# A change to a kernel

A Trainium2 kernel in raw Bass. Each change is traced through the code before it is run; then its result is given, and at the end why.

## The inputs

From the reference program:

~~~python
kernel_name = 'mk_adj_resnorm_d4_adj_r2_0249e4'
~~~

The reference program's inputs, by name, type and shape:

~~~text
x: float32 [8, 1024, 128]
adj: float32 [1024, 1024]
L0_gnn_weight: float32 [128, 128]
L0_gnn_bias: float32 [128]
L1_gnn_q: float32 [128, 128]
L1_gnn_k: float32 [128, 128]
L1_gnn_v: float32 [128, 128]
L2_gnn_g_w: float32 [257]
L2_gnn_g_b: float32 []
L2_gnn_weight: float32 [128, 128]
L2_gnn_bias: float32 [128]
L3_gnn_weight: float32 [3, 1, 128, 128]
L3_gnn_bias: float32 [1, 1, 128]
~~~

## The kernel

This version passes the check below. Parts that the changes do not touch are left out, as marked.

~~~python
import concourse.bass as bass
from concourse import mybir
from contextlib import ExitStack
import numpy as np
F32 = mybir.dt.float32
F16 = mybir.dt.float16
U32 = mybir.dt.uint32
ALU = mybir.AluOpType
ACT = mybir.ActivationFunctionType
AX = mybir.AxisListType
B, N, D = 8, 1024, 128
P = 128
C = N // P
HALF = 512
EPS = 1e-5
NORM_FLOOR = 1e-12
MIN_MAX = 1e-30
POW2_MASK = 0x7F800000
X_UP = 16.0
# ... lines 20 to 36 stand in the diff
V_CHUNKS = 5
# ... lines 38 to 40 left out
class Count:
    def __init__(self, eng, sem, b, per):
        self.eng, self.sem, self.base, self.per, self.n = eng, sem, b * per, per, 0
    def mark(self, ins):
        ins.then_inc(self.sem, 1)
        self.n += 1
    def wait(self):
        self.eng.wait_ge(self.sem, self.base + self.n)
    def link(self, ins):
        self.mark(ins)
        self.wait()
    def end(self):
        assert self.n == self.per, (self.n, self.per)
class Stage:
    def __init__(self, x3, xq, gr, pq, u, outb, acc):
        self.x3, self.xq, self.gr, self.pq, self.u, self.outb, self.acc = x3, xq, gr, pq, u, outb, acc
def adj_resnorm(nc, x, adj, w0, b0, q, k, v, gw, gb, w2, b2, w3, b3, out):
    ctx = ExitStack()
    with ctx:
        def sb(name, shape, dt=F32):
            return ctx.enter_context(nc.sbuf_tensor(name, shape, dt))
# ... lines 62 to 65 left out
        adjT = sb("adjT", [P, C, N])
        a_hi = sb("a_hi", [P, C, N], F16)
        a_lo = sb("a_lo", [P, C, N], F16)
        lap = sb("lap", [P, 2, C, N], F16)
        adj_rows = lap[:].rearrange("p a c n -> p (a c n)").bitcast(F32).rearrange("p (c n) -> p c n", c=C)
        ident = sb("ident", [P, P])
        ident_up = sb("ident_up", [P, P], F16)
        ones = sb("ones", [P, P])
        w2_sb = sb("w2_sb", [P, D])
        w0s, ms, vs, w2s = (sb(n_, [P, 2, D], F16) for n_ in ("w0s", "ms", "vs", "w2s"))
        w3s = sb("w3s", [P, 3, 2, D], F16)
        wjp = sb("wjp", [P, 4])
        b0_bc, b2_bc, b3_bc, wj_bc, wi_bc = (sb(n_, [P, D]) for n_ in ("b0_bc", "b2_bc", "b3_bc", "wj_bc", "wi_bc"))
        wr_gb = sb("wr_gb", [P, 2])
# ... lines 80 to 86 stand in the diff
        yT = sb("yT", [P, 2, N], F16)
        x1 = sb("x1", [P, C, D])
        x1T = sb("x1T", [P, 2, N], F16)
        gr = sb("gr", [P, 2, N], F16)
# ... lines 91 to 96 left out
        w0_sb, q_sb, k_sb, v_sb, qT, kT, m_sb = (x2[:, j] for j in range(7))
# ... lines 98 to 101 left out
        tmp = sb("tmp", [P, C, D])
# ... lines 103 to 106 left out
        w3_sb, w3c = x3[:, 0:3], x3[:, 3:6]
        xq = sb("xq", [P, 2, N], F16)
        pq = sb("pq", [P, C, D])
        u = sb("u", [P, C, D])
        outb = sb("outb", [P, C, D])
        stats = sb("stats", [P, 5, C, 2, 3])
        pair = sb("pair", [P, C, 2])
        minus_half = sb("minus_half", [P, C])
# ... lines 115 to 123 stand in the diff
        m7 = ps("m7", [P, HALF])
        r2 = av[:].rearrange("p a n -> p (a n)")[:, 0:N]
        def cd(ap):
# ... lines 127 to 134 stand in the diff
                 "xx_mm xb_c xb_ok y2_mm y2_hi y2_lo rr_mm p2_mm l2_c x3t_mm x3t_hi x3t_lo "
                 "r_mm r_hi r_lo p_mm p_cp u_mm u_ok t_mm q_ok q_hi q_lo o_mm fa f_c stored").split()
        names += [f"ln{k_}{end}" for k_ in range(4) for end in ("", "_r", "_v", "_a")]
        S = {n_: sem(n_) for n_ in names}
        adj_in = [sem(f"adj_in{c}") for c in range(C)]
        block = ctx.enter_context(nc.Block())
        def half(h):
            return slice(h * HALF, (h + 1) * HALF)
        def chunk(c):
            return slice(c * P, (c + 1) * P)
        def half_chunks(h):
            return slice(h * C // 2, (h + 1) * C // 2)
        def is_first(i, n):
            return isinstance(i, int) and i == n
# ... lines 149 to 158 left out
        def _(sp):
            sp.dma_start(x0[:], x_v[0]).then_inc(S["x_in"], 16)
# ... lines 161 to 171 stand in the diff
                    sp.wait_ge(S["e0"], i + 1)
                    sp.dma_start(x0[:], x_v[i + 1]).then_inc(S["x_in"], 16)
                if last:
                    sp.wait_ge(S["ln3_a"], i - 1)
                    sp.dma_start(out_v[i - 2], outb[:]).then_inc(S["stored"], 16)
# ... lines 177 to 185 left out
        def _(pool):
            nc.gpsimd.memset(ident[:], 0.0).then_inc(S["ident_ok"], 1)
            pool.wait_ge(S["ident_ok"], 1)
            nc.gpsimd.affine_select(out=ident[:], in_=ident[:], compare_op=ALU.not_equal, fill=1.0, base=0,
                                    pattern=[[-1, P]], channel_multiplier=1).then_inc(S["ident_ok"], 1)
            nc.gpsimd.memset(minus_half[:], -0.5).then_inc(S["ident_ok"], 1)
            pool.wait_ge(S["ident_ok"], 3)
# ... lines 193 to 199 stand in the diff
                    return
                if prev:
# ... lines 202 to 213 stand in the diff
                    norm_root(1, i)
# ... lines 215 to 218 left out
            norm_root(2, B - 1)
# ... lines 220 to 226 stand in the diff
        def _(act):
            for dst, src in ((q_sb, q), (k_sb, k)):
                act.dma_start(dst, src).then_inc(S["wq_in"], 16)
            for dst, src in ((w0_sb, w0), (v_sb, v), (w2_sb[:], w2)):
                act.dma_start(dst, src).then_inc(S["w_in"], 16)
            act.dma_start(w3_sb, w3.rearrange("k o c d -> c (k o) d")).then_inc(S["w_in"], 16)
            def copy(dst, src, scale=1.0, **more):
                return nc.scalar.activation(dst, src, ACT.Copy, scale=scale, **more)
            def x0_hi(b):
                act.wait_ge(S["x_st"], 5 * (b + 1))
                copy(x0s[:, 0], x0[:], xinv[:]).then_inc(S["x_hi"], 1)
            x0_hi(0)
            for c in range(C):
# ... lines 240 to 255 stand in the diff
                l_.then_inc(S[f"ln{k_}_a"], 1)
# ... lines 257 to 262 left out
            def y2_hi(b, h):
                act.wait_ge(S["y2_mm"], 2 * b + h + 1)
                copy(yT[:, 0, half(h)], r1[:, half(h)] if is_first(b, B - 1) else m7[:], Y2_DOWN).then_inc(S["y2_hi"], 1)
            def x3t_hi(z, b, h):
                act.wait_ge(S["x3t_mm"], 2 * b + h + 1)
# ... lines 268 to 277 stand in the diff
                    act.wait_ge(S["u_mm"], b + 1)
                copy(cd(z.xq[:, 0])[:, half_chunks(h)], z.pq[:, half_chunks(h)]).then_inc(S["q_hi"], 1)
            def body(i, nxt, cur, prev, last):
# ... lines 281 to 285 left out
                def y0_half(h):
                    act.wait_ge(S["y0_mm"], 2 * (i + 1) + h + 1)
                    if prev and h == 0:
                        act.wait_ge(S["p2_mm"], i)
                    copy(yT[:, 0, half(h)], m7[:] if is_first(i, 0) else r1[:, half(h)], Y0_DOWN).then_inc(S["y0_hi"], 1)
# ... lines 291 to 296 left out
                if cur:
                    for t in range(C):
# ... lines 299 to 302 left out
                        nc.scalar.activation(att[:, s], (r1, r0)[t % 2][:], ACT.Tanh, scale=c_tanh).then_inc(S["th"], 1)
                        act.wait_ge(S["th"], t8 + t + 1)
                        nc.scalar.activation(att[:, s], att[:, s], ACT.Exp, scale=TANH_CAP).then_inc(S["ex"], 1)
                        if t >= 1:
# ... lines 307 to 327 stand in the diff
                    act.wait_ge(S["y0_mm"], 2 * (i + 1))
# ... lines 329 to 344 stand in the diff
                    for h in range(2):
                        x3t_hi(z_all, i - 1, h)
                    for h in range(2):
# ... lines 348 to 355 stand in the diff
                if prev:
                    q_hi(z_all, i - 1, 0)
                if nxt:
                    norm(0, i + 1, x1, V_CHUNKS)
# ... lines 360 to 367 stand in the diff
                    norm(1, i, x2, V_CHUNKS)
                if nxt:
# ... lines 370 to 374 left out
                    for h in range(2):
                        act.wait_ge(S["v_mm"], 2 * (i + 1) + h + 1)
                        if cur and h == 0:
                            act.wait_ge(S["av_mm"], C * (i + 1))
# ... lines 379 to 386 stand in the diff
            norm(1, B - 1, x2, V_CHUNKS)
# ... lines 388 to 406 left out
            for h in range(2):
                r_hi(z_end, B - 1, h)
            p_copy(z_end, B - 1)
            for h in range(2):
# ... lines 411 to 417 stand in the diff
                l_.then_inc(S["ln3_a"], 1)
        @block.vector
        def _(dve):
            tt = nc.vector.tensor_tensor
            ts = nc.vector.tensor_scalar
            stt = nc.vector.scalar_tensor_tensor
            def row(ap, n=C):
                return ap.unsqueeze(1).to_broadcast([P, n, D])
            def chunk_stats(k_, src, chunks=range(C)):
                for j in chunks:
                    l_ = nc.vector.bn_stats(stats[:, k_, j].rearrange("p a k -> p (a k)"), src[:, j])
                return l_
# ... lines 430 to 458 stand in the diff
                l_.then_inc(S[f"ln{k_}_v"], 1)
            nc.vector.memset(ones[:], 1.0)
# ... lines 461 to 485 left out
            dve.wait_ge(S["qk_t"], 1)
            nc.vector.tensor_copy(qT, m7[:, 0:P])
            nc.vector.tensor_copy(kT, m7[:, P:2 * P]).then_inc(S["qk_c"], 1)
# ... lines 489 to 504 stand in the diff
                ch.link(ts(wjp[:, 1:2].bitcast(U32), wjp[:, 1:2].bitcast(U32), POW2_MASK, None, ALU.bitwise_and))
                ts(wjp[:, 3:4], wjp[:, 1:2], 1.0 / (X_UP * SJ_UP), None, ALU.mult)
                ch.link(nc.vector.reciprocal(wjp[:, 2:3], wjp[:, 1:2]))
# ... lines 508 to 557 stand in the diff
            def y2_lo(b, h):
                src = r1[:, half(h)] if is_first(b, B - 1) else m7[:]
                split_lo(yT[:, 1, half(h)], src, Y2_DOWN, yT[:, 0, half(h)], "y2", 2 * b + h + 1)
# ... lines 561 to 583 left out
            def l2_end(ch, z, b):
                dve.wait_ge(S["p2_mm"], b + 1)
                ch.link(stt(z.x3[:], cd(z.acc[:]), c_l2, z.x3[:], ALU.mult, ALU.add))
                ch.end()
# ... lines 588 to 597 stand in the diff
                dve.wait_ge(S["p_cp"], b + 1)
                stt(z.pq[:, hc], cd(z.acc[:])[:, hc], 2.0 * Q_DOWN / LAP_UP, z.pq[:, hc],
                    ALU.mult, ALU.add).then_inc(S["q_ok"], 1)
            def q_lo(z, b, h):
                hc = half_chunks(h)
                dve.wait_ge(S["q_hi"], 2 * b + h + 1)
                tt(cd(z.xq[:, 1])[:, hc], z.pq[:, hc], cd(z.xq[:, 0])[:, hc], ALU.subtract).then_inc(S["q_lo"], 1)
            def end_sum(b, h):
                hc = half_chunks(h)
# ... lines 607 to 638 left out
            def body(i, nxt, cur, prev, last):
# ... lines 640 to 652 left out
                def y0_half(h):
                    split_lo(yT[:, 1, half(h)], m7[:] if is_first(i, 0) else r1[:, half(h)], Y0_DOWN, yT[:, 0, half(h)], "y0", 2 * (i + 1) + h + 1)
# ... lines 655 to 679 left out
                if cur:
                    for t in range(1, C):
# ... lines 682 to 687 left out
                        if t == 3 and last:
# ... lines 689 to 712 stand in the diff
                    return
# ... lines 714 to 734 left out
                if prev:
# ... lines 736 to 743 stand in the diff
                    ch.link(ts(c_y, c_y0[:], c_w0, None, ALU.mult))
                    def y_half(h):
# ... lines 746 to 759 stand in the diff
                if nxt:
                    ch.link(y_half(1))
# ... lines 762 to 775 left out
                    ln_stats(1, i, x2)
# ... lines 777 to 786 stand in the diff
                        l_ = stt(x1[:, j], x1[:, j], small[:, 4, ROOT, j:j + 1], x0[:, j], ALU.mult, ALU.add)
# ... lines 788 to 790 left out
                if cur and nxt and not prev:
                    ln_arg(1, i)
# ... lines 793 to 801 stand in the diff
                    ln_shift(0, i + 1)
                    ln_norm(0, i + 1, x1)
# ... lines 804 to 807 left out
# ... lines 808 to 822 stand in the diff
# ... lines 823 to 829 left out
                if nxt:
                    for h in range(2):
                        hc = half_chunks(h)
# ... lines 833 to 840 stand in the diff
# ... lines 841 to 908 left out
            def end_part(h, first, end):
                hc = slice(first, end)
                dve.wait_ge(S["o_mm"], 2 * B - 1 + h)
                stt(z.u[:, hc], cd((r1[:], r2)[h])[:, hc], c_o, z.u[:, hc], ALU.mult, ALU.add).then_inc(S["fa"], 1)
                dve.wait_ge(S["fa"], 2 * B - 1 + h)
# ... lines 914 to 925 stand in the diff
                            ALU.mult, ALU.add)
# ... lines 927 to 932 left out
        def _(pe):
            mm = nc.tensor.matmul
# ... lines 935 to 941 left out
            nc.tensor.transpose(m7[:, P:2 * P], k_sb, ident[:]).then_inc(S["qk_t"], 1)
            def split_product(dst, s_hi, s_lo, m_hi, m_lo, start, stop):
                mm(dst, s_hi, m_hi, start=start, stop=False, skip_group_check=True)
                mm(dst, s_hi, m_lo, start=False, stop=False, skip_group_check=True)
                return mm(dst, s_lo, m_hi, start=False, stop=stop, skip_group_check=True)
# ... lines 947 to 950 left out
            def project_half(dst, srcT, w_hi, w_lo, h):
                for j in range(h * C // 2, (h + 1) * C // 2):
                    l_ = split_product(dst[:, chunk(j)], srcT[:, 0, chunk(j)], srcT[:, 1, chunk(j)], w_hi, w_lo, True, True)
                return l_
# ... lines 955 to 963 left out
            def adj_x0(h, first=0, last_=C, dst=r1, at=None):
                own = [m for m in range(C) if m // (C // 2) == h]
                order = own + [m for m in range(C) if m not in own]
                for n_ in range(first, last_):
                    m = order[n_]
                    l_ = split_product(dst[:, half(h if at is None else at)], x0s[:, 0, m], x0s[:, 1, m], a_hi[:, m, half(h)],
                                       a_lo[:, m, half(h)], n_ == 0, n_ == C - 1)
                    if m in own:
                        for part in range(2):
                            mm(dst[:, chunk(m if at is None else m % (C // 2))], x0s[:, part, m], ident_up[:], start=False, stop=False,
                               skip_group_check=True)
                if last_ == C:
                    l_.then_inc(S["y0_mm"], 1)
# ... lines 977 to 986 left out
            def sum_x2(dst):
                for j in range(C):
                    mm(dst[:, 0:3], x2s[:, 0, j], one_sj[:, j], start=(j == 0), stop=False, skip_group_check=True)
                    l_ = mm(dst[:, 0:2], x2s[:, 1, j], one_sj[:, j, 0:2], start=False, stop=(j == C - 1),
                            skip_group_check=True)
                l_.then_inc(S["xx_mm"], 1)
            def sums_w2(dst, b):
# ... lines 994 to 1003 stand in the diff
                l_.then_inc(S["tr"], 1)
# ... lines 1005 to 1021 stand in the diff
# ... lines 1022 to 1028 left out
                    dst = (r1, r0)[t % 2]
# ... lines 1030 to 1115 left out
                if prev:
# ... lines 1117 to 1119 left out
                    project(r0, yT, w2s[:, 0], w2s[:, 1]).then_inc(S["p2_mm"], 1)
                if nxt:
                    if cur:
                        pe.wait_ge(S["th"], t8 + C - 1)
# ... lines 1124 to 1139 stand in the diff
                    pe.wait_ge(S["ln2_v"], i)
                    transpose_half(r0, x3, 0).then_inc(S["x3t_mm"], 1)
                    pe.wait_ge(S["ln2_a"], i)
                    transpose_half(r0, x3, 1).then_inc(S["x3t_mm"], 1)
                if nxt:
                    layer0_half(1)
                if prev:
# ... lines 1147 to 1155 left out
                    project_half(r2, xq, w3s[:, 2, 0], w3s[:, 2, 1], 1).then_inc(S["u_mm"], 1)
                    pe.wait_ge(S["p_cp"], i)
                    if is_first(i, 1):
# ... lines 1159 to 1169 stand in the diff
                    pe.wait_ge(S["ln0_a"], i + 2)
                    transpose_half(r1, x1, 1).then_inc(S["x1t_mm"], 1)
                if prev:
                    apply_laplacian(r0, gr, C - 1, C).then_inc(S["t_mm"], 1)
# ... lines 1174 to 1179 stand in the diff
                                      True, True).then_inc(S["g_mm"], 1)
                    for h in range(2):
                        project_half(r1, x1T, vs[:, 0], vs[:, 1], h).then_inc(S["v_mm"], 1)
# ... lines 1183 to 1258 left out
~~~

## The check

Each version is built for the chip and then run in the instruction-level simulator with its race detector on. The run must end, and the outputs must be finite and agree with the reference within bounds. A version can fail by a data race, a semaphore race, a deadlock, NaN or inf, wrong values, a read of memory that it has not written, or a refusal by the build. The simulator fills memory that was never written with NaN and refuses most reads of bytes that still belong to an earlier tile.

## Change 1, to the kernel above

~~~diff
--- before.py
+++ after.py
@@ -20,17 +20,19 @@
 SUM_UP = 4096.0
 SJ_UP = 1024.0
 W_DOWN = 1.0 / 32
+R_DOWN = 1.0 / 512
 Q_DOWN = 1.0 / 4
 ADJ_UP = 256.0
-LAP_UP = 64.0
+LAP_UP = 256.0
 LO_UP = 2048.0
 P_UP = 16.0
 Y0_DOWN = 1.0 / 1024
 Y2_DOWN = 1.0 / 1024
 TANH_CAP = 8.0
 ROOT, ARG, SHIFT = 5, 6, 7
-LN_ARG = 5
-LN_LINKS = 6
+LN_ARG = (4, 4, 5, 4)
+LN_LINKS = (5, 5, 6, 5)
+DVE_COPIES = 2
 END_PARTS = ((0, 6), (6, 8))
 END = 4
 L2_LINKS = 4
@@ -80,7 +82,8 @@
         wmax, wpow, winv = (sb(n_, [P, 5]) for n_ in ("wmax", "wpow", "winv"))
         coef = sb("coef", [P, 8])
         c_w0, c_tanh, c_v, c_l2, c_u, c_o = (coef[:, j:j + 1] for j in range(6))
-        deg, dis = sb("deg", [P, C]), sb("dis", [P, C])
+        deg, dis, dis2, root_deg, eps_deg, lap_s = (sb(n_, [P, C]) for n_ in ("deg", "dis", "dis2", "root_deg", "eps_deg", "lap_s"))
+        b3_rows = sb("b3_rows", [P, C, D])
         x0 = sb("x0", [P, C, D])
         xmax, xpow, xinv, c_y0 = (sb(n_, [P, 1]) for n_ in ("xmax", "xpow", "xinv", "c_y0"))
         x0s = sb("x0s", [P, 2, C, D], F16)
@@ -115,9 +118,6 @@
         small = sb("small", [P, 5, 8, C])
         rsum, rinv = sb("rsum", [P, 9]), sb("rinv", [P, C])
         junk = att[:].rearrange("p r n -> p (r n)").bitcast(F16)
-        dis_bc = pq[:].rearrange("p c d -> p (c d)")
-        lap_f = u[:].rearrange("p c d -> p (c d)")
-        lap_g = outb[:].rearrange("p c d -> p (c d)")
         r0 = ps("r0", [P, N])
         r1 = ps("r1", [P, N])
         av = ps("av", [P, 3, HALF])
@@ -127,8 +127,8 @@
             return ap.rearrange("p (c d) -> p c d", c=C)
         z_all = Stage(x3, xq, gr, pq, u, outb, r0)
         z_end = Stage(cd(att[:, 0]), x1T, p_hi[:, 0:2], cd(att[:, 1]), cd(att[:, 2]), cd(att[:, 3]), r1)
-        names = ("w_in wq_in x_in ident_ok const_ok qk_t qk_c m_cp m_mm w_max w_sum w_red w_ok wj_c "
-                 "tr adj_hi adj_cp adj_lo deg_ok diag_ok dbc_mm lap_st lap_hi lap_lo "
+        names = ("w_in bc_in wq_in iu_ok x_in ident_ok const_ok qk_t qk_c m_cp m_mm w_max w_sum w_red w_ok wj_c "
+                 "tr adj_hi adj_cp adj_cv adj_lo deg_ok lap_sc lap_hi lap_lo b3_ok "
                  "norm_r dis_ok x_max x_sum x_st x_hi x_lo "
                  "y0_mm y0_hi y0_lo p0_mm e0_c e0 x1t_mm x1t_hi x1t_lo g_mm g_hi g_lo v_mm v_hi v_s v_lo "
                  "s_mm th ex pm ph pl av_mm e1a e1a_c x2_hi sj_c e1b "
@@ -161,11 +161,10 @@
             adj_v = adj.rearrange("(c p) m -> c p m", p=P)
             for c in range(C):
                 sp.dma_start(adj_rows[:, c, :], adj_v[c]).then_inc(adj_in[c], 16)
-                if c == 1:
-                    for dst, src in ((b0_bc[:], b0), (b2_bc[:], b2), (b3_bc[:], b3.rearrange("a b d -> (a b d)")),
-                                     (wj_bc[:], gw[0:D]), (wi_bc[:], gw[D:2 * D]),
-                                     (wr_gb[:, 0:1], gw[2 * D:2 * D + 1]), (wr_gb[:, 1:2], gb)):
-                        sp.dma_start(dst, src.partition_broadcast(P)).then_inc(S["w_in"], 16)
+            for dst, src in ((b0_bc[:], b0), (b2_bc[:], b2), (b3_bc[:], b3.rearrange("a b d -> (a b d)")),
+                             (wj_bc[:], gw[0:D]), (wi_bc[:], gw[D:2 * D]),
+                             (wr_gb[:, 0:1], gw[2 * D:2 * D + 1]), (wr_gb[:, 1:2], gb)):
+                sp.dma_start(dst, src.partition_broadcast(P)).then_inc(S["bc_in"], 16)
             out_v = out.rearrange("b (c p) d -> b p c d", p=P)
             def body(i, nxt, cur, prev, last):
                 if nxt and cur:
@@ -193,7 +192,7 @@
             def inverse_root(dst, src):
                 return nc.gpsimd.tensor_tensor(dst, src, minus_half[:], ALU.pow)
             def norm_root(k_, b):
-                pool.wait_ge(S[f"ln{k_}"], LN_LINKS * b + LN_ARG)
+                pool.wait_ge(S[f"ln{k_}"], LN_LINKS[k_] * b + LN_ARG[k_])
                 inverse_root(small[:, k_, ROOT], small[:, k_, ARG]).then_inc(S[f"ln{k_}_r"], 1)
             def body(i, nxt, cur, prev, last):
                 if is_first(i, B - 1):
@@ -202,12 +201,12 @@
                     norm_root(2, i - 1)
                 if last:
                     norm_root(3, i - 2)
+                if nxt:
+                    pool.wait_ge(S["e0_c"], 8 * (i + 2))
+                    inverse_root(small[:, 4, ROOT], small[:, 4, ARG]).then_inc(S["norm_r"], 1)
                 if is_first(i, -1):
                     pool.wait_ge(S["deg_ok"], C)
                     inverse_root(dis[:], deg[:]).then_inc(S["dis_ok"], 1)
-                if nxt:
-                    pool.wait_ge(S["e0_c"], 8 * (i + 2))
-                    inverse_root(small[:, 4, ROOT], small[:, 4, ARG]).then_inc(S["norm_r"], 1)
                 if nxt:
                     norm_root(0, i + 1)
                 if cur:
@@ -220,7 +219,7 @@
             norm_root(3, B - 2)
             for h, part in enumerate(END_PARTS):
                 hc = slice(*part)
-                pool.wait_ge(S["ln3"], LN_LINKS * (B - 1) + LN_ARG * (h + 1))
+                pool.wait_ge(S["ln3"], LN_LINKS[3] * (B - 1) + LN_ARG[3] * (h + 1))
                 nc.gpsimd.tensor_tensor(small[:, END, ROOT, hc], small[:, END, ARG, hc], minus_half[:, hc],
                                         ALU.pow).then_inc(S["ln3_r"], 1)
         @block.scalar
@@ -240,16 +239,27 @@
                 act.wait_ge(S["tr"], c + 1)
                 src = cd((r0[:], r2)[c % 2])
                 copy(a_hi[:, :, chunk(c)], src, ADJ_UP).then_inc(S["adj_hi"], 1)
-                copy(adjT[:, :, chunk(c)], src, LO_UP * P_UP).then_inc(S["adj_cp"], 1)
+                if c == C - 1:
+                    act.wait_ge(S["adj_lo"], C)
+                if c >= DVE_COPIES:
+                    copy(adjT[:, :, chunk(c)], src, LO_UP * P_UP).then_inc(S["adj_cp"], 1)
+                if c == C - 3:
+                    act.wait_ge(S["y0_mm"], 1)
+                    copy(yT[:, 0, half(0)], r1[:, half(0)], Y0_DOWN).then_inc(S["y0_hi"], 1)
             def degrees(first, last_):
                 for c in range(first, last_):
                     copy(junk[:, c * N:(c + 1) * N], adj_rows[:, c, :], accum_out=deg[:, c:c + 1]).then_inc(S["deg_ok"], 1)
             def lap_hi_part(*rows):
+                act.wait_ge(S["lap_sc"], 1)
                 for c in rows:
-                    act.wait_ge(S["lap_st"], 2 * (c + 1))
-                    copy(lap[:, 0, c, :], (lap_f, lap_g)[c % 2]).then_inc(S["lap_hi"], 1)
+                    copy(lap[:, 0, c, :], adjT[:, c, :], lap_s[:, c:c + 1]).then_inc(S["lap_hi"], 1)
+            def bias_rows():
+                act.wait_ge(S["bc_in"], 16 * 7)
+                for c in range(C):
+                    l_ = copy(b3_rows[:, c], b3_bc[:], root_deg[:, c:c + 1])
+                l_.then_inc(S["b3_ok"], 1)
             def norm(k_, b, t, first):
-                act.wait_ge(S[f"ln{k_}"], LN_LINKS * (b + 1))
+                act.wait_ge(S[f"ln{k_}"], LN_LINKS[k_] * (b + 1))
                 for j in range(first, C):
                     l_ = nc.scalar.activation(t[:, j], t[:, j], ACT.Identity, scale=small[:, k_, ROOT, j:j + 1],
                                               bias=small[:, k_, SHIFT, j:j + 1])
@@ -268,10 +278,10 @@
                 copy(z.xq[:, 0, half(h)], z.acc[:, half(h)], X_UP).then_inc(S["x3t_hi"], 1)
             def r_hi(z, b, h):
                 act.wait_ge(S["r_mm"], 2 * b + h + 1)
-                copy(z.gr[:, 0, half(h)], r2[:, half(h)], W_DOWN).then_inc(S["r_hi"], 1)
+                copy(z.gr[:, 0, half(h)], r2[:, half(h)], R_DOWN).then_inc(S["r_hi"], 1)
             def p_copy(z, b):
                 act.wait_ge(S["p_mm"], b + 1)
-                copy(z.pq[:], cd(z.acc[:]), W_DOWN * Q_DOWN).then_inc(S["p_cp"], 1)
+                copy(z.pq[:], cd(z.acc[:]), R_DOWN * Q_DOWN).then_inc(S["p_cp"], 1)
             def q_hi(z, b, h):
                 act.wait_ge(S["q_ok"], 2 * b + h + 1)
                 if h == 0:
@@ -307,21 +317,13 @@
                             p_hi_part(t - 1)
                         if t == 5 and prev:
                             y2_half(0)
-                        if is_first(i, 1) and t in (2, 4, 7):
-                            lap_hi_part({2: 5, 4: 6, 7: 7}[t])
                         if is_first(i, 0):
                             if t == 1:
                                 act.wait_ge(S["y0_mm"], 2)
                                 x0_hi(1)
-                            if t == 2:
-                                lap_hi_part(2)
-                            if t == 5:
-                                lap_hi_part(3)
                     if is_first(i, 0):
                         y0_half(0)
                     p_hi_part(C - 1)
-                    if is_first(i, 0):
-                        lap_hi_part(4)
                 if is_first(i, B - 1):
                     return
                 if nxt and prev:
@@ -329,16 +331,18 @@
                     x0_hi(i + 1)
                 if prev:
                     y2_half(1)
-                if nxt and not is_first(i, 0):
+                if nxt and prev:
                     y0_half(0)
                 if prev:
                     norm(2, i - 1, x3, V_CHUNKS)
-                if is_first(i, -1):
-                    degrees(0, 5)
                 if nxt:
                     y0_half(1)
                 if is_first(i, -1):
-                    degrees(5, C)
+                    degrees(0, C)
+                    lap_hi_part(0, 1)
+                if is_first(i, 0):
+                    lap_hi_part(2, 3, 4, 5, 6, 7)
+                    bias_rows()
                 if prev:
                     if last:
                         act.wait_ge(S["o_mm"], 2 * (i - 1))
@@ -348,8 +352,6 @@
                         r_hi(z_all, i - 1, h)
                     if last:
                         act.wait_ge(S["q_lo"], 2 * (i - 1))
-                    if is_first(i, 1):
-                        act.wait_ge(S["lap_st"], 2 * C)
                     p_copy(z_all, i - 1)
                 if last:
                     norm(3, i - 2, outb, 0)
@@ -360,8 +362,6 @@
                     for h in range(2):
                         act.wait_ge(S["x1t_mm"], 2 * (i + 1) + h + 1)
                         copy(x1T[:, 0, half(h)], r1[:, half(h)], X_UP).then_inc(S["x1t_hi"], 1)
-                if is_first(i, -1):
-                    lap_hi_part(0)
                 if prev:
                     q_hi(z_all, i - 1, 1)
                 if cur:
@@ -379,8 +379,6 @@
                         copy(vhi[:, half_chunks(h), 0:D], cd(r1[:])[:, half_chunks(h)], W_DOWN).then_inc(S["v_hi"], 1)
                     act.wait_ge(S["v_hi"], 2 * (i + 2))
                     copy(vhs[:, :, 0:D], vhi[:, :, 0:D], 1.0 / LO_UP).then_inc(S["v_s"], 1)
-                if is_first(i, -1):
-                    lap_hi_part(1)
                 if cur:
                     copy_x2(i)
             iterations(act, body)
@@ -411,7 +409,7 @@
                 q_hi(z_end, B - 1, h)
             norm(3, B - 2, outb, 0)
             for h, (first, end) in enumerate(END_PARTS):
-                act.wait_ge(S["ln3"], LN_LINKS * (B - 1) + 2 * LN_ARG + 1 + h)
+                act.wait_ge(S["ln3"], LN_LINKS[3] * (B - 1) + 2 * LN_ARG[3] + 1 + h)
                 for j in range((first + end) // 2, end):
                     l_ = nc.scalar.activation(z_end.outb[:, j], z_end.outb[:, j], ACT.Identity,
                                               scale=small[:, END, ROOT, j:j + 1], bias=small[:, END, SHIFT, j:j + 1])
@@ -430,29 +428,38 @@
             def ln_stats(k_, b, src):
                 chunk_stats(k_, src).then_inc(S[f"ln{k_}"], 1)
             def ln_arg(k_, b, cs=slice(0, C), at=None, before=0):
-                ch = Count(dve, S[f"ln{k_}"], b, LN_ARG)
-                ch.base, ch.n = LN_LINKS * b + before, 1
+                ch = Count(dve, S[f"ln{k_}"], b, LN_ARG[k_])
+                ch.base, ch.n = LN_LINKS[k_] * b + before, 1
                 ch.wait()
                 at = k_ if at is None else at
                 st, sm = stats[:, at, cs], small[:, at, :, cs]
                 me, mo = st[:, :, 0, 1], st[:, :, 1, 1]
-                tt(sm[:, 0], me, mo, ALU.add)
-                tt(sm[:, 1], me, mo, ALU.subtract)
-                ch.link(tt(sm[:, 2], st[:, :, 0, 2], st[:, :, 1, 2], ALU.add))
-                tt(sm[:, 3], sm[:, 1], sm[:, 1], ALU.mult)
-                ch.link(ts(sm[:, 4], sm[:, 0], -0.5, None, ALU.mult))
-                ch.link(stt(sm[:, 0], sm[:, 3], D / 4.0, sm[:, 2], ALU.mult, ALU.add))
-                ch.mark(ts(sm[:, ARG], sm[:, 0], 1.0 / D, EPS, ALU.mult, ALU.add))
+                ch.mark(tt(sm[:, 0], me, mo, ALU.subtract))
+                stt(sm[:, 2], st[:, :, 0, 2], 0.0 if k_ == 3 else D * EPS, st[:, :, 1, 2], ALU.add, ALU.add)
+                stt(sm[:, 4], me, -1.0, mo, ALU.mult, ALU.subtract)
+                ch.wait()
+                if k_ == 3:
+                    stt(sm[:, 1], sm[:, 0], 0.25, sm[:, 0], ALU.mult, ALU.mult)
+                    ch.link(stt(sm[:, 3], sm[:, 2], 1.0 / D, eps_deg[:, cs], ALU.mult, ALU.add))
+                    ch.mark(tt(sm[:, ARG], sm[:, 3], sm[:, 1], ALU.add))
+                else:
+                    ch.link(stt(sm[:, 1], sm[:, 0], 0.25, sm[:, 0], ALU.mult, ALU.mult))
+                    if k_ == 2:
+                        ch.link(stt(sm[:, 3], sm[:, 2], 1.0 / D, sm[:, 1], ALU.mult, ALU.add))
+                        ch.mark(tt(sm[:, ARG], sm[:, 3], dis2[:, cs], ALU.mult))
+                    else:
+                        ch.mark(stt(sm[:, ARG], sm[:, 2], 1.0 / D, sm[:, 1], ALU.mult, ALU.add))
                 ch.end()
+            def shift(sm):
+                return stt(sm[:, SHIFT], sm[:, 4], 0.5, sm[:, ROOT], ALU.mult, ALU.mult)
             def ln_begin(k_, b, src):
                 ln_stats(k_, b, src)
                 ln_arg(k_, b)
             def ln_shift(k_, b):
                 dve.wait_ge(S[f"ln{k_}_r"], b + 1)
-                sm = small[:, k_]
-                tt(sm[:, SHIFT], sm[:, 4], sm[:, ROOT], ALU.mult).then_inc(S[f"ln{k_}"], 1)
+                shift(small[:, k_]).then_inc(S[f"ln{k_}"], 1)
             def ln_norm(k_, b, t):
-                dve.wait_ge(S[f"ln{k_}"], LN_LINKS * (b + 1))
+                dve.wait_ge(S[f"ln{k_}"], LN_LINKS[k_] * (b + 1))
                 sm = small[:, k_]
                 for j in range(V_CHUNKS):
                     l_ = ts(t[:, j], t[:, j], sm[:, ROOT, j:j + 1], sm[:, SHIFT, j:j + 1], ALU.mult, ALU.add)
@@ -489,16 +496,39 @@
             x0_lo(0)
             dve.wait_ge(S["m_mm"], 1)
             nc.vector.tensor_copy(m_sb, m7[:, 2 * P:3 * P]).then_inc(S["m_cp"], 1)
+            w_ch = Count(dve, S["w_red"], 0, 16)
             def weights_max():
-                dve.wait_ge(S["w_in"], 16 * 11)
-                tt(w3c[:, 2], w3_sb[:, 0], w3_sb[:, 2], ALU.subtract)
+                dve.wait_ge(S["w_in"], 16 * 4)
+                tt(w3c[:, 2], w3_sb[:, 0], w3_sb[:, 1], ALU.add)
                 nc.vector.tensor_copy(w3c[:, 0], w3_sb[:, 2])
-                nc.vector.tensor_copy(w3c[:, 1], w3_sb[:, 1]).then_inc(S["m_cp"], 1)
+                stt(w3c[:, 1], w3_sb[:, 2], 4.0, w3_sb[:, 1], ALU.mult, ALU.add).then_inc(S["m_cp"], 1)
                 dve.wait_ge(S["m_cp"], 2)
+                tt(w3c[:, 2], w3c[:, 2], w3_sb[:, 2], ALU.add).then_inc(S["m_cp"], 1)
+                dve.wait_ge(S["m_cp"], 3)
                 for j, w in enumerate((w0_sb, m_sb, v_sb, w2_sb[:], w3c.rearrange("p k d -> p (k d)"))):
                     nc.vector.tensor_reduce(wmax[:, j:j + 1], w, AX.X, ALU.max,
                                             apply_absolute_value=True).then_inc(S["w_max"], 1)
-            def weights():
+            def weights_scale():
+                dve.wait_ge(S["w_sum"], 1)
+                w_ch.link(ts(wpow[:], m7[:, 3 * P:3 * P + 5], MIN_MAX, None, ALU.max))
+                w_ch.link(ts(wpow[:].bitcast(U32), wpow[:].bitcast(U32), POW2_MASK, None, ALU.bitwise_and))
+                w_ch.link(nc.vector.reciprocal(winv[:], wpow[:]))
+                w_ch.link(ts(winv[:], winv[:], SUM_UP, None, ALU.mult))
+                xw = X_UP * SUM_UP
+                ts(c_w0, wpow[:, 0:1], 1.0 / (ADJ_UP * Y0_DOWN * SUM_UP), None, ALU.mult)
+                ts(c_tanh, wpow[:, 1:2], 1.0 / (X_UP * xw * W_DOWN * float(np.sqrt(float(D))) * TANH_CAP), None, ALU.mult)
+                ts(c_v, wpow[:, 2:3], 1.0 / (xw * W_DOWN), None, ALU.mult)
+                ts(c_u, wpow[:, 4:5], 1.0 / xw, None, ALU.mult)
+                ts(c_o, wpow[:, 4:5], 1.0 / (xw * R_DOWN * Q_DOWN * LAP_UP), None, ALU.mult)
+            def weights_split(*which):
+                parts = ((w0_sb, w0s[:, 0], w0s[:, 1]), (m_sb, ms[:, 0], ms[:, 1]),
+                         (v_sb, vs[:, 0], vs[:, 1]), (w2_sb[:], w2s[:, 0], w2s[:, 1]),
+                         (w3c, w3s[:, :, 0], w3s[:, :, 1]))
+                for j in which:
+                    w, hi, lo = parts[j]
+                    w_ch.link(ts(hi, w, winv[:, j:j + 1], None, ALU.mult))
+                    w_ch.mark(stt(lo, w, winv[:, j:j + 1], hi, ALU.mult, ALU.subtract))
+            def gate_weights():
                 ch = Count(dve, S["wj_c"], 0, 6)
                 ch.link(nc.vector.tensor_reduce(wjp[:, 0:1], wj_bc[:], AX.X, ALU.add, apply_absolute_value=True))
                 ch.link(ts(wjp[:, 1:2], wjp[:, 0:1], MIN_MAX, None, ALU.max))
@@ -508,50 +538,44 @@
                 ch.link(ts(wjp[:, 2:3], wjp[:, 2:3], SJ_UP, None, ALU.mult))
                 ch.link(ts(wj_bc[:], wj_bc[:], wjp[:, 2:3], None, ALU.mult))
                 ch.end()
-                dve.wait_ge(S["w_sum"], 1)
-                ch = Count(dve, S["w_red"], 0, 12)
-                ch.link(ts(wpow[:], m7[:, 3 * P:3 * P + 5], MIN_MAX, None, ALU.max))
-                ch.link(ts(wpow[:].bitcast(U32), wpow[:].bitcast(U32), POW2_MASK, None, ALU.bitwise_and))
-                ch.link(nc.vector.reciprocal(winv[:], wpow[:]))
-                ch.link(ts(winv[:], winv[:], SUM_UP, None, ALU.mult))
-                parts = ((w0_sb, w0s[:, 0], w0s[:, 1]), (m_sb, ms[:, 0], ms[:, 1]),
-                         (v_sb, vs[:, 0], vs[:, 1]), (w2_sb[:], w2s[:, 0], w2s[:, 1]),
-                         (w3c, w3s[:, :, 0], w3s[:, :, 1]))
-                for j, (w, hi, lo) in enumerate(parts):
-                    ch.link(ts(hi, w, winv[:, j:j + 1], None, ALU.mult))
-                    l_ = stt(lo, w, winv[:, j:j + 1], hi, ALU.mult, ALU.subtract)
-                ch.mark(l_)
-                xw = X_UP * SUM_UP
-                ts(c_w0, wpow[:, 0:1], 1.0 / (ADJ_UP * Y0_DOWN * SUM_UP), None, ALU.mult)
-                ts(c_tanh, wpow[:, 1:2], 1.0 / (X_UP * xw * W_DOWN * float(np.sqrt(float(D))) * TANH_CAP), None, ALU.mult)
-                ts(c_v, wpow[:, 2:3], 1.0 / (xw * W_DOWN), None, ALU.mult)
-                ts(c_u, wpow[:, 4:5], 1.0 / xw, None, ALU.mult)
-                ts(c_o, wpow[:, 4:5], 1.0 / (xw * W_DOWN * Q_DOWN * LAP_UP), None, ALU.mult)
-                ch.link(ts(c_l2, wpow[:, 3:4], 1.0 / (xw * ADJ_UP * Y2_DOWN), None, ALU.mult))
-                ch.link(ts(c_l2, c_l2, wr_gb[:, 0:1], None, ALU.mult))
-                ch.end()
+                w_ch.link(ts(c_l2, wpow[:, 3:4], 1.0 / (X_UP * SUM_UP * ADJ_UP * Y2_DOWN), None, ALU.mult))
+                w_ch.mark(ts(c_l2, c_l2, wr_gb[:, 0:1], None, ALU.mult))
+            dve.wait_ge(S["ident_ok"], 3)
+            ts(ident_up[:], ident[:], ADJ_UP, None, ALU.mult).then_inc(S["iu_ok"], 1)
             for c in range(C):
-                dve.wait_ge(S["adj_cp"], c + 1)
-                stt(a_lo[:, :, chunk(c)], adjT[:, :, chunk(c)], ADJ_UP / (LO_UP * P_UP), a_hi[:, :, chunk(c)],
-                    ALU.mult, ALU.subtract).then_inc(S["adj_lo"], 1)
-                if c == C // 2:
+                src = cd((r0[:], r2)[c % 2])
+                if c < DVE_COPIES:
+                    dve.wait_ge(S["adj_hi"], c + 1)
+                    ts(adjT[:, :, chunk(c)], src, LO_UP * P_UP, None, ALU.mult).then_inc(S["adj_cv"], 1)
+                    dve.wait_ge(S["adj_cv"], c + 1)
+                if c == C - 1:
+                    dve.wait_ge(S["adj_hi"], C)
+                    l_ = stt(a_lo[:, :, chunk(c)], src, ADJ_UP, a_hi[:, :, chunk(c)], ALU.mult, ALU.subtract)
+                else:
+                    if c >= DVE_COPIES:
+                        dve.wait_ge(S["adj_cp"], c + 1 - DVE_COPIES)
+                    l_ = stt(a_lo[:, :, chunk(c)], adjT[:, :, chunk(c)], ADJ_UP / (LO_UP * P_UP), a_hi[:, :, chunk(c)],
+                             ALU.mult, ALU.subtract)
+                l_.then_inc(S["adj_lo"], 1)
+                if c == 1:
                     weights_max()
-                if c == 0:
-                    dve.wait_ge(S["ident_ok"], 3)
-                    ts(ident_up[:], ident[:], ADJ_UP, None, ALU.mult).then_inc(S["adj_lo"], 1)
-            weights()
-            def lap_row(*rows):
-                for c in rows:
-                    f = (lap_f, lap_g)[c % 2]
-                    if c >= 2:
-                        dve.wait_ge(S["lap_lo"], c - 1)
-                    stt(f, adjT[:, c, :], dis[:, c:c + 1], dis_bc, ALU.mult, ALU.mult).then_inc(S["lap_st"], 1)
-                    dve.wait_ge(S["lap_st"], 2 * c + 1)
-                    stt(f[:, chunk(c)], ident[:], LAP_UP, f[:, chunk(c)], ALU.mult, ALU.add).then_inc(S["lap_st"], 1)
+                if c == 3:
+                    weights_scale()
+                    weights_split(0)
+                if c == 5:
+                    dve.wait_ge(S["y0_hi"], 1)
+                    stt(yT[:, 1, half(0)], r1[:, half(0)], Y0_DOWN, yT[:, 0, half(0)], ALU.mult, ALU.subtract).then_inc(S["y0_lo"], 1)
+            def lap_scales():
+                dve.wait_ge(S["dis_ok"], 1)
+                tt(dis2[:], dis[:], dis[:], ALU.mult)
+                stt(lap_s[:], dis[:], -LAP_UP / (LO_UP * P_UP), dis[:], ALU.mult, ALU.mult)
+                ts(eps_deg[:], deg[:], EPS, None, ALU.mult)
+                tt(root_deg[:], deg[:], dis[:], ALU.mult).then_inc(S["lap_sc"], 1)
             def lap_lo_part(*rows):
                 for c in rows:
                     dve.wait_ge(S["lap_hi"], c + 1)
-                    tt(lap[:, 1, c, :], (lap_f, lap_g)[c % 2], lap[:, 0, c, :], ALU.subtract).then_inc(S["lap_lo"], 1)
+                    stt(lap[:, 1, c, :], adjT[:, c, :], lap_s[:, c:c + 1], lap[:, 0, c, :],
+                        ALU.mult, ALU.subtract).then_inc(S["lap_lo"], 1)
             def split_lo(dst, src, scale, hi, name, count):
                 dve.wait_ge(S[name + "_hi"], count)
                 stt(dst, src, scale, hi, ALU.mult, ALU.subtract).then_inc(S[name + "_lo"], 1)
@@ -588,10 +612,12 @@
             def x3t_lo(z, b, h):
                 split_lo(z.xq[:, 1, half(h)], z.acc[:, half(h)], X_UP, z.xq[:, 0, half(h)], "x3t", 2 * b + h + 1)
             def r_lo(z, b, h):
-                split_lo(z.gr[:, 1, half(h)], r2[:, half(h)], W_DOWN, z.gr[:, 0, half(h)], "r", 2 * b + h + 1)
+                split_lo(z.gr[:, 1, half(h)], r2[:, half(h)], R_DOWN, z.gr[:, 0, half(h)], "r", 2 * b + h + 1)
             def u_part(z, b):
                 dve.wait_ge(S["u_mm"], b + 1)
-                stt(z.u[:], cd(r2), c_u, row(b3_bc[:]), ALU.mult, ALU.add).then_inc(S["u_ok"], 1)
+                if is_first(b, 0):
+                    dve.wait_ge(S["b3_ok"], 1)
+                stt(z.u[:], cd(r2), c_u, b3_rows[:], ALU.mult, ALU.add).then_inc(S["u_ok"], 1)
             def q_part(z, b, h):
                 hc = half_chunks(h)
                 dve.wait_ge(S["t_mm"], 2 * b + h + 1)
@@ -689,24 +715,23 @@
                             relu_residual()
                         if t == 5 and prev:
                             y2_lo(i - 1, 0)
-                        if is_first(i, 1):
-                            if t in (1, 3, 6):
-                                lap_row({1: 5, 3: 6, 6: 7}[t])
-                            if t in (2, 5, 7):
-                                lap_lo_part({2: 5, 5: 6, 7: 7}[t])
+                        if is_first(i, 1) and t != 4:
+                            lap_lo_part(t + 1 if t < 4 else t)
                         if is_first(i, 0):
                             if t == 1:
                                 x0_lo(1)
-                            if t == 3:
-                                lap_lo_part(2)
-                                lap_row(3)
+                            if t == 2:
+                                gate_weights()
+                            if t == 4:
+                                lap_lo_part(0)
+                            if t == 5:
+                                weights_split(3, 4)
+                                w_ch.end()
+                            if t == 6:
+                                lap_lo_part(1)
                     if is_first(i, 0):
                         y0_half(0)
                     p_lo_part(C - 1)
-                    if is_first(i, 0):
-                        lap_lo_part(3)
-                        lap_row(4)
-                        lap_lo_part(4)
                     if nxt and prev:
                         x0_lo(i + 1)
                 if is_first(i, B - 1):
@@ -736,8 +761,8 @@
                     ln_norm(2, i - 1, x3)
                 if last:
                     ln_shift(3, i - 2)
-                if nxt and not cur:
-                    y0_half(0)
+                if is_first(i, -1):
+                    dve.wait_ge(S["bc_in"], 16 * 7)
                 if nxt:
                     c_y = small[:, 4, 2, 0:1]
                     ch = Count(dve, S["e0_c"], i + 1, 8)
@@ -746,14 +771,9 @@
                         hc = half_chunks(h)
                         dve.wait_ge(S["p0_mm"], 2 * (i + 1) + h + 1)
                         return stt(x1[:, hc], cd(r1[:])[:, hc], c_y, row(b0_bc[:], C // 2), ALU.mult, ALU.add)
-                    if prev:
-                        ch.link(y_half(0))
-                        chunk_stats(4, x1, range(C // 2))
-                        y0_half(1)
-                    else:
-                        y0_half(1)
-                        ch.link(y_half(0))
-                        chunk_stats(4, x1, range(C // 2))
+                    ch.link(y_half(0))
+                    y0_half(1)
+                    chunk_stats(4, x1, range(C // 2))
                 if prev:
                     for h in range(2):
                         x3t_lo(z_all, i - 1, h)
@@ -777,10 +797,7 @@
                 if cur and not nxt:
                     ln_arg(1, i)
                 if is_first(i, -1):
-                    dve.wait_ge(S["dis_ok"], 1)
-                    for c in range(C):
-                        l_ = ts(tmp[:, c], ident[:], dis[:, c:c + 1], None, ALU.mult)
-                    l_.then_inc(S["diag_ok"], 1)
+                    weights_split(1, 2)
                 if nxt:
                     dve.wait_ge(S["norm_r"], i + 2)
                     for j in range(C):
@@ -793,9 +810,7 @@
                 if prev:
                     u_part(z_all, i - 1)
                 if is_first(i, -1):
-                    dve.wait_ge(S["dbc_mm"], 1)
-                    ts(dis_bc, r0[:], -LAP_UP / (LO_UP * P_UP), None, ALU.mult).then_inc(S["diag_ok"], 1)
-                    dve.wait_ge(S["diag_ok"], 2)
+                    lap_scales()
                 if prev:
                     q_part(z_all, i - 1, 0)
                 if nxt:
@@ -808,15 +823,11 @@
                 if prev:
                     ln_arg(1, i)
                     q_lo(z_all, i - 1, 0)
-                if is_first(i, -1):
-                    lap_row(0)
                 def x1t_half(h):
                     split_lo(x1T[:, 1, half(h)], r1[:, half(h)], X_UP, x1T[:, 0, half(h)], "x1t", 2 * (i + 1) + h + 1)
                 if nxt:
                     x1t_half(0)
                     x1t_half(1)
-                if is_first(i, -1):
-                    lap_row(1)
                 if prev:
                     q_part(z_all, i - 1, 1)
                 if prev:
@@ -833,8 +844,6 @@
                         split_lo(vlo[:, hc], cd(r1[:])[:, hc], W_DOWN, vhi[:, hc, 0:D], "v", 2 * (i + 1) + h + 1)
                 if is_first(i, -1):
                     x0_max(1)
-                    lap_lo_part(0, 1)
-                    lap_row(2)
                 if cur:
                     for k_ in range(4):
                         sj_step(sj_ch, i, k_)
@@ -914,12 +923,12 @@
                 stt(z.outb[:, hc], z.u[:, hc], 0.0, z.x3[:, hc], ALU.max, ALU.add).then_inc(S["f_c"], 1)
                 dve.wait_ge(S["f_c"], B + h)
                 chunk_stats(END, z.outb, range(first, end)).then_inc(S["ln3"], 1)
-                ln_arg(3, B - 1, hc, END, LN_ARG * h)
+                ln_arg(3, B - 1, hc, END, LN_ARG[3] * h)
             def end_norm(h, first, end):
                 dve.wait_ge(S["ln3_r"], B + h)
                 sm = small[:, END, :, first:end]
-                links = LN_LINKS * (B - 1) + 2 * LN_ARG + 1 + h
-                tt(sm[:, SHIFT], sm[:, 4], sm[:, ROOT], ALU.mult).then_inc(S["ln3"], 1)
+                links = LN_LINKS[3] * (B - 1) + 2 * LN_ARG[3] + 1 + h
+                shift(sm).then_inc(S["ln3"], 1)
                 dve.wait_ge(S["ln3"], links)
                 for j in range(first, (first + end) // 2):
                     l_ = ts(z.outb[:, j], z.outb[:, j], small[:, END, ROOT, j:j + 1], small[:, END, SHIFT, j:j + 1],
@@ -994,10 +1003,22 @@
                 pe.wait_ge(S["xb_ok"], b + 1)
                 mm(dst[:, 0:P], xb[:, 0], w2_sb[:], start=True, stop=True)
                 mm(dst[:, P:2 * P], xb[:, 1], w2_sb[:], start=True, stop=True).then_inc(S["rr_mm"], 1)
+            def adj_x0_chunk(c):
+                pe.wait_ge(S["adj_lo"], c + 1)
+                for n_, m in enumerate([c] + [m for m in range(C) if m != c]):
+                    l_ = split_product(r1[:, chunk(c)], x0s[:, 0, m], x0s[:, 1, m], a_hi[:, m, chunk(c)],
+                                       a_lo[:, m, chunk(c)], n_ == 0, n_ == C - 1)
+                    if m == c:
+                        for part in range(2):
+                            mm(r1[:, chunk(c)], x0s[:, part, m], ident_up[:], start=False, stop=False, skip_group_check=True)
+                if c % (C // 2) == C // 2 - 1:
+                    l_.then_inc(S["y0_mm"], 1)
             for c in range(C):
                 pe.wait_ge(adj_in[c], 16)
-                if c >= 2:
-                    pe.wait_ge(S["adj_cp"], c - 1)
+                if c >= 2 and c - 2 < DVE_COPIES:
+                    pe.wait_ge(S["adj_cv"], c - 1)
+                if c - 2 >= DVE_COPIES:
+                    pe.wait_ge(S["adj_cp"], c - 1 - DVE_COPIES)
                 buf = (r0[:], r2)[c % 2]
                 for m in range(C):
                     l_ = nc.tensor.transpose(buf[:, chunk(m)], adj_rows[:, c, chunk(m)], ident[:])
@@ -1005,17 +1026,18 @@
                 if c == 0:
                     pe.wait_ge(S["qk_c"], 1)
                     mm(m7[:, 2 * P:3 * P], qT, kT, start=True, stop=True).then_inc(S["m_mm"], 1)
-                if c == C - 1:
-                    pe.wait_ge(S["m_cp"], 1)
+                if c == 1:
+                    pe.wait_ge(S["x_lo"], 1)
+                    pe.wait_ge(S["iu_ok"], 1)
+                if c == 3:
                     pe.wait_ge(S["w_max"], 5)
                     mm(m7[:, 3 * P:3 * P + 5], ones[:], wmax[:], start=True, stop=True).then_inc(S["w_sum"], 1)
-                if c >= C - 3:
-                    if c == C - 3:
-                        pe.wait_ge(S["x_lo"], 1)
-                        pe.wait_ge(S["adj_lo"], 1 + C // 2)
-                    adj_x0(0, 2 * (c - C + 3), 2 * (c - C + 4))
-            adj_x0(0, C - 2)
-            pe.wait_ge(S["adj_lo"], C + 1)
+                if c >= 1:
+                    adj_x0_chunk(c - 1)
+            pe.wait_ge(S["y0_lo"], 1)
+            pe.wait_ge(S["w_red"], 6)
+            project_half(r1, yT, w0s[:, 0], w0s[:, 1], 0).then_inc(S["p0_mm"], 1)
+            adj_x0_chunk(C - 1)
             def body(i, nxt, cur, prev, last):
                 t8 = i * C
                 def scores(t):
@@ -1124,16 +1146,14 @@
                     if prev:
                         pe.wait_ge(S["x_lo"], i + 2)
                         adj_x0(0)
-                    if prev or not cur:
+                    if prev:
                         adj_x0(1, 0, C - 3)
                 def layer0_half(h):
                     pe.wait_ge(S["y0_lo"], 2 * (i + 1) + h + 1)
                     project_half(r1, yT, w0s[:, 0], w0s[:, 1], h).then_inc(S["p0_mm"], 1)
                 if nxt:
-                    if is_first(i, -1):
-                        adj_x0(1, C - 3)
-                        pe.wait_ge(S["w_red"], 12)
-                    layer0_half(0)
+                    if not is_first(i, -1):
+                        layer0_half(0)
                     if prev:
                         adj_x0(1, C - 3)
                 if prev:
@@ -1159,11 +1179,6 @@
                         pe.wait_ge(S["lap_lo"], C)
                     apply_laplacian(r0, gr, 0, C // 2).then_inc(S["t_mm"], 1)
                     apply_laplacian(r0, gr, C // 2, C - 1)
-                if is_first(i, -1):
-                    pe.wait_ge(S["diag_ok"], 1)
-                    for c in range(C):
-                        l_ = mm(r0[:, chunk(c)], ones[:], tmp[:, c], start=True, stop=True)
-                    l_.then_inc(S["dbc_mm"], 1)
                 if nxt:
                     pe.wait_ge(S["ln0_v"], i + 2)
                     transpose_half(r1, x1, 0).then_inc(S["x1t_mm"], 1)
@@ -1174,6 +1189,8 @@
                 if nxt:
                     if prev:
                         pe.wait_ge(S["u_ok"], i)
+                    if is_first(i, -1):
+                        pe.wait_ge(S["w_red"], 10)
                     for h in range(2):
                         pe.wait_ge(S["x1t_lo"], 2 * (i + 1) + h + 1)
                         split_product(r2[:, half(h)], ms[:, 0], ms[:, 1], x1T[:, 0, half(h)], x1T[:, 1, half(h)],
~~~

### Trace

1. Hunks in diff order.
 - Constants: `R_DOWN`, `LAP_UP` 64→256, per-k `LN_ARG`/`LN_LINKS`, `DVE_COPIES`.
 - SBUF: `dis2`, `root_deg`, `eps_deg`, `lap_s`, `b3_rows`; the views `dis_bc`, `lap_f`, `lap_g` go.
 - Semaphores: `bc_in`, `iu_ok`, `adj_cv`, `lap_sc`, `b3_ok` added; `dbc_mm`, `diag_ok`, `lap_st` removed.
 - SP: seven broadcasts follow the adjacency loads and count on `bc_in`.
 - Pool: per-k waits; `norm_r` before `dis_ok`.
 - ACT: `adjT` copied for c>=2 only, early `y0_hi`, lap rows from `adjT`, `bias_rows`, `R_DOWN`.
 - DVE: new `ln_arg`, `shift`, split weight work, `lap_scales`, `b3_rows` in `u_part`, new y0 order.
 - PE: `adj_x0_chunk` per chunk into r1, `layer0_half(0)` moved ahead of the body, `w_red` waits 6 and 10.

2. Algebra. With L = I + M, the sum is x(w0+w1+w2) + Mx(w1+4w2) + 2MMx·w2. `w3c[:, 2]` becomes w0+w1 and then +w2, `w3c[:, 1]` is 4·w2+w1, and `w3c[:, 0]` is w2. The lap row factor is -dis², which fits features multiplied by sqrt(deg). For k=2, ARG times `dis2` gives a root multiplied by sqrt(deg). `b3_rows` is scaled by `root_deg`, and k=3 uses `eps_deg`. The scales agree: `p_copy` has R_DOWN·Q_DOWN, `q_part` divides by LAP_UP, and `c_o` has R_DOWN·Q_DOWN·LAP_UP. This closes for the printed lines.

3. Adjacency loop, first trips. At c=0 ACT writes a_hi from r0 (`adj_hi`=1). DVE waits for that, then copies r0 to adjT (`adj_cv`=1). PE c=2 waits `adj_cv`>=1 before it overwrites r0, and c=3 waits 2. That order also keeps ACT and DVE off one bank together, as the Trainium skill's PSUM page requires.

4. Middle trips. PE c=4 waits `adj_cp` >= 4-1-2 = 1, which is chunk 2, the last in r0. DVE c=2 waits `adj_cp`>=1. PE c=3 waits `w_max`>=5, supplied by DVE at c=1; DVE c=3 waits `w_sum`, and PE issues it before `adj_x0_chunk(2)`, which needs only `adj_lo` 3. At c=5 ACT waits `y0_mm`>=1. PE raises it in `adj_x0_chunk(3)`, issued at PE c=4 with `adj_lo`>=4. No cycle.

5. Last trip. At c=7 DVE waits `adj_hi`>=8 and reads r2. ACT waits `adj_lo`>=8 before its `adjT` copy reads r2. PE's next r2 write is the g product, behind `x1t_lo`, which follows `x1t_hi` on ACT, later than that copy. Closed.

6. PSUM groups. Does `start=True` per chunk destroy sums in the same r1 bank? Each chunk's group is complete before the next begins, and the PSUM page says that only bits are cleared, not data. ACT and DVE read r1 half 0 while PE writes chunks 4 to 7, in the other bank. PE waits `y0_lo`>=1 before `project_half(..., 0)` reuses half 0. Closed.

7. `w_red` counts. Scale gives 4, split(0) 6, split(1,2) 10, gate 12, split(3,4) 16, equal to the `Count` size. PE waits 6 for w0s and 10 for ms and vs. w2s is first read at i=1, behind `y2_lo`, a later DVE product. `m_cp` reaches 3 before the reductions. Closed.

8. Lap rows. ACT at i=-1 waits `lap_sc`. DVE reaches `lap_scales` after p0, y0 and `norm_r`, and its ACT needs (`y0_hi` 2, `deg_ok` 8) were issued before ACT's wait. Pool now serves `norm_r` before `dis_ok`, so DVE's earlier wait is met. `lap_hi` runs 1..8. `lap_lo_part` gets 0 and 1 at i=0, then 2, 3, 4 at t=1,2,3 and 5, 6, 7 at t=5,6,7, so PE's `lap_lo`>=8 is met. The overwritten `adj_rows` were already read: degrees → `deg_ok` → `dis_ok` → `lap_sc`. Closed. `dis2` and `eps_deg` reach later DVE reads through `lap_sc` → ACT → `lap_hi`. Closed.

9. Order at i=0: `y_half(0)` now precedes `y0_half(1)`. It needs `p0_mm`>=3, and `layer0_half(0)` needs `y0_lo`>=3, given after the attention loop. PE's m7 product for half 1 stands in omitted lines. No cycle is visible.

10. LayerNorm counts. k=0,1: stats 1, mark 2, link 3, mark 4, shift 5. k=2: 1, 2, 3, 4, 5, shift 6. k=3: 1, 2, link 3, mark 4, shift 5. All agree with the tuples. The ending uses 4·(h+1) and 8+1+h, also consistent.

11. Data ordering inside `ln_arg`. The new lines are `ch.mark(tt(sm[:, 0], me, mo, ...))`, then an unmarked `stt(sm[:, 2], ...)`, an unmarked `stt(sm[:, 4], ...)`, then `ch.wait()`. The count is 2, and the increment that makes it 2 sits on the first instruction. The wait covers sm[:, 0] only. Is any read of sm[:, 2] reached before a later link?
 - k=0,1: `ch.link(stt(sm[:, 1], ...))` waits for 3, from an instruction behind both stts on the in-order Vector queue. The next reads sm[:, 2] and sm[:, 1]. Closed.
 - k=2: the same link stands before the read of sm[:, 2]. Closed.
 - k=3: `stt(sm[:, 1], ...)` has no increment, and next comes `ch.link(stt(sm[:, 3], sm[:, 2], 1.0 / D, eps_deg[:, cs], ...))`. Its operand sm[:, 2] was written after the count-2 increment, and the link's wait comes after this read. No semaphore orders that write with this read.

12. Does queue order save k=3? The Vector page of the Trainium skill says that DRAIN does not make a same-engine read-after-write safe, though it reports that one intervening op removed the stale read in its measurement. Here sm[:, 4] and sm[:, 1] intervene, so silicon might give right numbers. The check, however, has a race detector and asks for an ordering. The old code put its increment on the third instruction, `ch.link(tt(sm[:, 2], ...))`, covering all three. The pair is unordered in every k=3 call, for the `last` iterations and for both END parts.

13. Other new accesses. `u_part` waits `b3_ok` at b=0, and its increment is on the last row copy. `bc_in` waits for all 112. `b3_rows` adds 4 KiB, and the SBUF total cannot be formed from the printed lines.

14. Weighing. Startup, counts, banks and algebra close. The fault left is the k=3 read of sm[:, 2] with no wait that covers its write. It does not depend on the schedule, since no semaphore chain exists. A detector tolerant of same-engine distance is the main way to pass. The forecast is a reported data race in SBUF.

Verdict before the run: it fails with a data race (chance of passing: 27 in 100).

### Result

The version failed with a data race.

~~~text
RaceCondition: Single-core race (core 0)
READ(small) without proper synchronization with prior op WRITE(small) which is DVE instruction #463, but this READ is only synchronized with DVE instructions through #462.
Prior Instruction I-2047 : DVE TensorScalarPtr out=[dt.float32@small_set+208:[[320, 128], [1, 8]]] in=[dt.float32@stats_set+146:[[240, 128], [6, 8]], 0, dt.float32@stats_set+149:[[240, 128], [6, 8]]] op0=AluOpType.add reverse0=False op1=AluOpType.add reverse1=False apply_transpose=False is_tensor_scalar_addr=False is_scalar_tensor_tensor=True is_tensor_tensor_scan=False negate_second_output=False 
Current Instruction I-2051 : DVE TensorScalarPtr out=[dt.float32@small_set+216:[[320, 128], [1, 8]]] in=[dt.float32@small_set+208:[[320, 128], [1, 8]], 0.0078125, dt.float32@eps_deg_set:[[8, 128], [1, 8]]] op0=AluOpType.mult reverse0=False op1=AluOpType.add reverse1=False apply_transpose=False is_tensor_scalar_addr=False is_scalar_tensor_tensor=True is_tensor_tensor_scan=False negate_second_output=False  update:S[ln3]++1
~~~

## Trying a fix

Step 11 found this. `small_set+208` is `sm[:, 2]` for k=3, written by I-2047 (#463). I-2051 reads it for `sm[:, 3]`, synchronized only through #462, the marked `sm[:, 0]`. The count-2 increment must sit on the `sm[:, 2]` write, which mends the END calls too.

~~~diff
--- before.py
+++ after.py
@@ -435,6 +435,6 @@
                 st, sm = stats[:, at, cs], small[:, at, :, cs]
                 me, mo = st[:, :, 0, 1], st[:, :, 1, 1]
-                ch.mark(tt(sm[:, 0], me, mo, ALU.subtract))
-                stt(sm[:, 2], st[:, :, 0, 2], 0.0 if k_ == 3 else D * EPS, st[:, :, 1, 2], ALU.add, ALU.add)
+                tt(sm[:, 0], me, mo, ALU.subtract)
+                ch.mark(stt(sm[:, 2], st[:, :, 0, 2], 0.0 if k_ == 3 else D * EPS, st[:, :, 1, 2], ALU.add, ALU.add))
                 stt(sm[:, 4], me, -1.0, mo, ALU.mult, ALU.subtract)
                 ch.wait()
~~~

The wait for count 2 now covers both `sm[:, 0]` and `sm[:, 2]`, and every later count stays the same. `sm[:, 4]` stays outside that wait, but it precedes the counted ARG write, and `shift` follows Pool's root of ARG. No space or values change. The remaining risk is a second fault hidden behind this one, in the ending or in left-out lines. A pass is likely. Chance of passing: 82 in 100.

The patched version passed the check.

The run confirms that an increment on the `sm[:, 2]` write orders the k=3 read, and that the unchanged counts still fit; the patched version was not run on a chip. The patch cures the fault for the check. The word "must" in the try is too strict: the increment could also sit on the `sm[:, 4]` write, which follows the `sm[:, 2]` write on the Vector queue and precedes the wait. It gives up a wait that ends after `sm[:, 0]` alone, also for k=0, 1 and 2, where the link on `sm[:, 1]` already covered `sm[:, 2]`.

## Why change 1 failed

The rule that decides the case is the race detector's: a read must be synchronized with the write before it, and a wait covers the Vector queue only up to the counted instruction. Before the change, `ch.link(tt(sm[:, 2], ...))` put the increment on that write itself. The Vector page of the Trainium skill adds that DRAIN does not make such a read safe, though one intervening op removed the stale read in its measurement; two intervene here.

On a chip. Only the checker objects to this; by the code and the pages no harm to the result on a chip follows (not run).

The trace in hindsight. Steps 11 and 12 decided it, and both hold. The recounts hold as well: `LN_LINKS` 5, 5, 6, 5; `w_red` 4, 6, 10, 12, 16; `adj_cp` threshold 1 at c=4; `lap_lo` reaching 8.

Step 12's doubt is settled: intervening instructions do not satisfy the detector. The patched version also settles the SBUF total left open in step 13 and, for the simulator only, the cycle that step 9 could not exclude because the m7 product stands in omitted lines.

To carry over. When a chain of same-engine instructions is shortened and its increment moves to an earlier one, list for each branch which writes fall after the last counted increment, and check that each is covered by a wait before its first read.
